# A change to a kernel

A Trainium2 kernel in raw Bass. Each change is traced through the code before it is run; then its result is given, and at the end why.

## The inputs

The reference program's inputs, by name, type and shape:

~~~text
x: float32 [8, 256, 1024]
itok_B_2_6: int32 [8]
itok_B_1_7: int32 [8]
L0_cond_W_gate: float32 [2752, 1024]
L0_cond_W_up: float32 [2752, 1024]
L0_cond_W_down: float32 [1024, 2752]
L0_cond_A_gate: float32 [1, 16, 16, 1024]
L0_cond_B_gate: float32 [1, 16, 2752, 16]
L0_cond_A_up: float32 [1, 16, 16, 1024]
L0_cond_B_up: float32 [1, 16, 2752, 16]
L0_cond_A_down: float32 [1, 16, 16, 2752]
L0_cond_B_down: float32 [1, 16, 1024, 16]
L1_cond_weight: float32 [1024, 1024]
L1_cond_bias: float32 [1024]
L1_cond_lora_a_weights: float32 [8, 16, 1024]
L1_cond_lora_b_weights: float32 [8, 1024, 16]
L1_cond_scaling_factors: float32 [8]
~~~

## The kernel

This version passes the check below. Parts that the changes do not touch are left out, as marked.

~~~python
from contextlib import ExitStack
import concourse.bass as bass
from concourse import mybir
F32 = mybir.dt.float32
F32R = mybir.dt.float32r
ACT = mybir.ActivationFunctionType
ALU = mybir.AluOpType
P = 128
Q = 32
NQ = P // Q
KT = 8
KP = KT // 2
TT = 512
T = 1024
HALVES = 2
RAW = 3
# ... lines 17 to 23 stand in the diff
MOVES = {"P1": "B11", "P2": "B21", "P3": "B22", "P4": "T4", "P5": "T1", "P6": "T2", "P7": "T3"}
PLAIN = 2
REGIONS = ["B11", "B21", "T2", "B22", "T1", "T3", "T4"]
def build(nc, x, l0_index, l1_index, w_gate, w_up, w_down, a_gate, b_gate, a_up, b_up, a_down, b_down,
          w_out, bias_in, a_out, b_out, scale_in, out):
    NB, NS, H = x.shape
    F = w_gate.shape[0]
    R = a_gate.shape[2]
    HQ = H // NQ
    FB = 256
    FULL = F // P
    UNITS = FULL + 1
    ALL = HALVES * UNITS
    HC = P // 2
    BLOCKS = 11
# ... lines 39 to 41 left out
    act_d = nc.dram_tensor("act_scratch", [UNITS, P, HALVES * T], F32, kind="Internal").ap()
    tt_d = nc.dram_tensor("sums_scratch", [4, BLOCKS - 1, P, HALVES * TT], F32, kind="Internal").ap()
    xt_d = nc.dram_tensor("xt_scratch", [KT, P, HALVES * T], F32, kind="Internal").ap()
    with ExitStack() as ctx:
        def sem(name):
            return ctx.enter_context(nc.semaphore(name))
        base = -(-nc.sbuf_base // 64) * 64
        ctx.enter_context(nc.sbuf_tensor("arena", [P, 212832 // 4], F32))
        def at(name, offset, shape, dtype=F32):
            return nc.alloc_sbuf_tensor_at(name, shape, dtype, offset=base + offset)
# ... lines 52 to 62 left out
        p1buf, qbuf, vbuf0, c21buf, s1buf = (at(n, 180224 + 2048 * j, [P, TT]) for j, n in enumerate(
            ("p1buf", "qbuf", "vbuf0", "c21buf", "s1buf")))
        vbuf1 = at("vbuf1", 147456, [P, TT])
        t1buf = at("t1buf", 209632, [P, TT])
        AG = [at(f"AG{p}", 172032 + 4096 * (1 - p), [P, KT, 2, 2, Q], F32R) for p in range(2)]
        Tm = [at("Tm_g", 190464, [96, T], F32R), at("Tm_u", 194560, [96, T], F32R)]
        Bf = [at(f"Bf{j}", 198656 + 2048 * j, [96, 2, 2, P], F32R) for j in range(2)]
# ... lines 70 to 81 stand in the diff
        Wd = at("Wd", 131072, [P, 2, 2, KT, P], F32R)
        act_full = at("act_full", 172032, [P, 2, HALVES * T], F32R)
        act_last = at("act_last", 188416, [P, HALVES * T], F32R)
        stage = [at(f"stage{j}", 114688 + 8192 * j, [P, HALVES * T]) for j in range(2)]
        turned = [at("turned0", 155648, [P, 1024]), at("turned1", 151552, [P, 1024])]
        tw_down = at("tw_down", 114688, [Q, HALVES * T])
        Td = at("Td", 122880, [96, HALVES * T], F32R)
        Bd = [at(f"Bd{p}", 65536 + 4096 * p, [96, KT, P], F32R) for p in range(4)]
# ... lines 90 to 141 left out
            def after(self, name):
                return self.value[name]
# ... lines 144 to 182 left out
        ITEMS = [(U, item, s) for U, s in STAGES for item in USES[s]]
        w_at = {(U, item): n for n, (U, item, _) in enumerate(ITEMS)}
        w_hi, w_lo = sem("w_hi"), sem("w_lo")
        first_full = {"G": sem("first_gate"), "U": sem("first_up")}
# ... lines 187 to 195 left out
        act_stored = [sem(f"act_stored{c}") for c in range(2)]
# ... lines 197 to 201 left out
        t_made, t_stored = ([sem(f"{n}{i + 1}") for i in range(4)] for n in ("t_made", "t_stored"))
# ... lines 203 to 207 left out
        T_OF = {"P2": ("B21", 1, 0), "P1": ("B11", 0, 0), "P3": ("B22", 1, 1), "P7": ("B12", 0, 1)}
        B_STAGES = [(g, name, h) for g in range(2) for name in PRODUCTS for h in range(2)]
        STEPS = GROUP * len(B_STAGES)
        def raw_at_step(q):
# ... lines 212 to 219 left out
                items.append(("D", 8 + (q - 61) // 2, (q - 61) % 2))
            if q in (90, 92):
                items.append(("D", BLOCKS - 1, (q - 90) // 2))
# ... lines 223 to 229 stand in the diff
                h, u = divmod(U, UNITS)
                if u == 0:
                    if h == 1:
                        order += [("x", 1, 6), ("x", 1, 7)]
                    order += [("Ag", h, 1), ("G", U + 1), ("b", h, 0), ("U", U + 1)]
# ... lines 235 to 269 left out
            return 8 if item[0] == "G" and half_tile(item[1]) else 4
# ... lines 271 to 294 left out
        def wait_stage(eng, U, stage):
            eng.wait_ge(pe_a.sem, pe_a.after((U, stage)))
# ... lines 297 to 299 left out
        MOVING = []
# ... lines 301 to 314 left out
        mv_loaded = [sem(f"mv_loaded{j}") for j in range(STAGING)]
        def wait_mv_low(eng, n):
            order = mv_lo_d if mv_by_vector(n) else mv_lo_p
            eng.wait_ge(order.sem, order.after(n))
# ... lines 319 to 358 left out
        T_STAGES = [s for s, (g, name, h) in enumerate(B_STAGES) if name in T_OF]
        tb_added = Order("tb_added", T_STAGES)
# ... lines 361 to 369 left out
        bb = BLOCKS - 1
# ... lines 371 to 376 left out
        pair_of = {s: n % 4 for n, s in enumerate(B_OPEN)}
        before_in_pair = {s: B_OPEN[n - 4] if n >= 4 else None for n, s in enumerate(B_OPEN)}
        T_ORDER = [i for i in RAW_ORDER if i[0] in ("Bd", "Al", "Wo") or i[:2] == ("D", BLOCKS - 1)]
        t_at = {item: n for n, item in enumerate(T_ORDER)}
        MADE = [i for i in T_ORDER if i not in (("Al",), ("Wo", 1))]
        MADE[MADE.index(("Wo", 0)) + 1:MADE.index(("Wo", 0)) + 1] = [("Wo", 1), ("Al",)]
# ... lines 383 to 389 stand in the diff
        last_hi, last_lo = sem("last_hi"), sem("last_lo")
        td_copied, td_before, td_summed, td_masked, td_hi, td_lo = (sem(n) for n in (
            "td_copied", "td_before", "td_summed", "td_masked", "td_hi", "td_lo"))
# ... lines 393 to 410 left out
        def wait_turned(eng, item):
# ... lines 412 to 420 left out
            elif kind == "b":
                eng.wait_ge(b_turned, BLOCKS * item[1] + item[2] + 1)
# ... lines 423 to 428 left out
            else:
                eng.wait_ge(it_turned, t_at[item] + 1)
# ... lines 431 to 469 left out
        def load_first(eng, kind, w):
            rows = w.rearrange("(g i) m -> i g m", i=Q)
            for c in range(NQ):
                eng.dma_start(raw_first[kind][c * Q:(c + 1) * Q, :].rearrange("i (q m) -> i q m", q=NQ),
                              rows[:, 0:2 * NQ:2, c * HQ:(c + 1) * HQ]).then_inc(first_full[kind], 16)
# ... lines 475 to 480 left out
        def store_out(eng, m, c, qs=range(NQ)):
# ... lines 482 to 490 left out
        def _(eng):
# ... lines 492 to 499 left out
            def turn_tile(item):
                kind, U = item
                if U == 0:
                    eng.wait_ge(first_full[kind], NQ * 16)
# ... lines 504 to 520 left out
                V.transpose(dst[:, :, :].rearrange("p k (q i) -> p k q i", q=NQ),
                            src[:, :].rearrange("p (q k i) -> p k q i", q=NQ, k=KT)).then_inc(done, 1)
# ... lines 523 to 531 left out
            def sums(U, which):
# ... lines 533 to 535 left out
                for i in which:
# ... lines 537 to 543 left out
                    elif i == 2:
# ... lines 545 to 547 left out
                        V.tensor_tensor(s2, s1, a11, ALU.subtract).then_inc(s_ready[1], 1)
                    elif i == 3:
                        V.tensor_tensor(s3, a11, a21, ALU.subtract).then_inc(s_ready[2], 1)
                    else:
                        eng.wait_ge(s_ready[1], seven_half(U))
                        V.tensor_tensor(s4, a12, s2, ALU.subtract).then_inc(s_ready[3], 1)
# ... lines 554 to 562 left out
            def turn_x(item):
                kind, h, n = item
                if kind == "x" and h == 0 and n >= 2:
                    first = n // 2 * 2
                    eng.wait_ge(x_first_full[first], NQ * 16)
# ... lines 568 to 614 left out
            def turn_ag(item):
                _, h, p = item
# ... lines 617 to 623 left out
            def turn_b(item):
                _, h, b = item
# ... lines 626 to 713 left out
            def add_v_third(U):
                vb = vbuf_of(U)
                wait_stage(eng, U, "P5")
# ... lines 717 to 789 left out
                turn_tile(("G", U + 1))
# ... lines 791 to 809 left out
                turn_tile(("G", U + 1))
# ... lines 811 to 835 left out
                turn_tile(("G", U + 1))
# ... lines 837 to 845 left out
            def unit(U):
# ... lines 847 to 854 left out
                turn_tile(("G", U + 1))
# ... lines 856 to 876 left out
                if h == 0 and u == FULL - 1:
                    turn_tile(("G", U + 2))
# ... lines 879 to 884 stand in the diff
            def last_unit(U):
                h = U // UNITS
                second_act(U - 1)
                if h == 0:
# ... lines 889 to 891 left out
                    x_low(1, "B21", 0)
                    turn_ag(("Ag", 1, 0))
# ... lines 894 to 905 stand in the diff
                dst = turned[n % 2]
                if n < 2:
                    eng.wait_ge(sw_lo, still_at[0, "P7", 4] + 1)
# ... lines 909 to 915 stand in the diff
                    V.transpose(dst[:, :], src[:, :]).then_inc(it_turned, 1)
                elif item[0] == "Bd":
                    V.transpose(dst[0:Q, :].rearrange("p (i j) -> p j i", j=Q),
                                src[0:Q, :].rearrange("p (b j r) -> p j b r", b=2, r=R)).then_inc(it_turned, 1)
                elif item[0] == "Al":
                    V.transpose(dst[:, :].rearrange("p (k w i) -> p w k i", k=KT, w=4),
                                src[:, :].rearrange("p (w k i) -> p w k i", k=KT, w=4)).then_inc(it_turned, 1)
                else:
                    V.transpose(dst[:, :].rearrange("p (k q i) -> p k q i", k=KT, q=NQ),
                                src[:, :].rearrange("p (q k i) -> p k q i", q=NQ, k=KT)).then_inc(it_turned, 1)
            def turn_down(bb, e):
                src = take(("D", bb, e))
                if bb < 2:
                    eng.wait_ge(spilled, 4 * 16)
                elif bb < 4:
                    wait_stage(eng, ALL - 1, "C")
                elif bb < 6:
                    wait_w_low(eng, ALL - 1, "S")
                    for i in range(4):
                        eng.wait_ge(s_ready[i], (seven if i > 1 else seven_half)(ALL - 1))
                elif bb == 6:
                    eng.wait_ge(act2_done, ALL)
                    for c in range(2):
                        eng.wait_ge(act_stored[c], 16 * ALL)
                        eng.wait_ge(t_stored[2 + c], 16 * HALVES * (BLOCKS - 1))
                elif bb == 7:
                    wait_stage(eng, ALL - 1, "C")
                    eng.wait_ge(act1_done, ALL)
                else:
                    eng.wait_ge(sw_lo, still_at[0, "P7", bb - len(DW)] + 1)
                    eng.wait_ge(sw_sum.sem, sw_sum.after((0, "P7", bb - len(DW))))
                for c in range(2):
                    last = V.transpose(
                        DW[bb % len(DW)][:, c, :, e * 64:(e + 1) * 64].rearrange("p k (q i) -> p q k i", q=2),
                        src[:, :].rearrange("p (q k c i) -> p c q k i", q=2, k=KT, c=2)[:, c])
                last.then_inc(dw_turned.up((bb, e)), 1)
            def down_sum(item):
# ... lines 953 to 958 left out
                elif name == "P6":
                    eng.wait_ge(sw_lo, still_at[g, "P5", j] + 1)
                    eng.wait_ge(sw_sum.sem, sw_sum.after((g, "P5", j)))
                    V.tensor_tensor(a22, a22, a11, ALU.subtract).then_inc(sw_sum.up(item), 1)
                elif name == "P3":
                    eng.wait_ge(sw_lo, still_at[g, "P2", j] + 1)
                    eng.wait_ge(sw_sum.sem, sw_sum.after((g, "P6", j)))
                    V.tensor_tensor(a12, a12, a22, ALU.subtract).then_inc(sw_sum.up(item), 1)
                else:
                    eng.wait_ge(sw_lo, still_at[g, "P1", j] + 1)
                    eng.wait_ge(sw_sum.sem, sw_sum.after((g, "P6", j)))
                    V.tensor_tensor(a11, a11, a21, ALU.subtract).then_inc(sw_sum.up(item), 1)
# ... lines 971 to 987 left out
            def read_t_bank(s):
# ... lines 989 to 993 left out
                if ("t", h, p) in written:
                    eng.wait_ge(tb_added.sem, tb_added.after(written["t", h, p]))
                    V.tensor_tensor(tacc[:, cols], tacc[:, cols], src, ALU.add).then_inc(tb_added.up(s), 1)
                else:
                    V.tensor_copy(tacc[:, cols], src).then_inc(tb_added.up(s), 1)
                written["t", h, p] = s
            def add_residual(item):
                _, pr, k = item
# ... lines 1002 to 1007 left out
            def down_step(q):
                s, banks = banks_at_step(q) if q >= 0 else (0, ())
                for p in banks:
                    read_bank(s, p)
                    if p == 0 and s in T_STAGES:
                        read_t_bank(s)
                for item in raw_at_step(q):
                    if item[0] == "r":
                        add_residual(item)
                for n in range(len(MOVING)):
                    if mv_step(n) == q and mv_by_vector(n):
                        moving_low(n)
                if 0 <= q < STEPS and B_STAGES[q // GROUP][2] == 0:
                    g, name, _ = B_STAGES[q // GROUP]
                    at_ = still_at[g, name, g * GROUP + q % GROUP] + GROUP
                    if at_ < len(STILL) and STILL[at_] in sw_sum.value:
                        down_sum(STILL[at_])
                for item in raw_at_step(q):
                    if item[0] == "D" and item[1] < BLOCKS - 1:
                        turn_down(*item[1:])
                    elif item[0] != "r":
                        turn_item(item)
                for bb in range(1, BLOCKS):
                    if AD_STEP[bb] == q:
# ... lines 1032 to 1043 stand in the diff
                    eng.wait_ge(ad_lo, bb)
                for w in range(4):
                    for q in range(NQ):
                        groups = (slice(q, q + 5 - q // 2 * 2, 4 - q // 2 * 2) if bb == BLOCKS - 1 else
# ... lines 1048 to 1054 stand in the diff
                src = ps[pair_of[s]]
                eng.wait_ge(pe_b.sem, pe_b.after(s))
                if k == "t":
                    eng.wait_ge(td_before, pr + 1)
                    for p in range(2):
                        one, part = tw_down[:, pr * T:][:, p * TT:(p + 1) * TT], src[:, p * TT:(p + 1) * TT]
# ... lines 1061 to 1068 left out
            def td_mask(pr):
                eng.wait_ge(td_summed, 3 * pr + 2)
                eng.wait_ge(b_added.sem, b_added.after((BLOCKS - 1, "t", pr)))
# ... lines 1072 to 1075 left out
            def last_low(pr):
                cols = slice(pr * T, (pr + 1) * T)
                eng.wait_ge(last_hi, pr + 1)
                V.tensor_tensor(act_last[HC:P, cols], stage[1][0:HC, cols], act_last[0:HC, cols].bitcast(F32),
                                ALU.subtract).then_inc(last_lo, 1)
            def td_first(pr):
                cols = slice(pr * T, (pr + 1) * T)
                eng.wait_ge(td_copied, pr + 1)
                V.tensor_tensor(tw_down[:, cols], tw_down[:, cols], tacc[0:Q, cols], ALU.add).then_inc(td_before, 1)
# ... lines 1085 to 1089 left out
            def x1_low(pr, k):
                eng.wait_ge(x1_hi, pr * KT + k + 1)
                V.tensor_tensor(X1lo[pr][:, k, :], acc[pr][:, k, :],
                                X1hi[pr][k // 4][:, k % 4, :].bitcast(F32), ALU.subtract).then_inc(x1_lo_d, 1)
            def last_block():
                for s in B_CLOSE:
                    _, k, pr = s
                    add_down(s)
                    if (k, pr) == ("t", 0):
# ... lines 1099 to 1104 stand in the diff
                        td_low(1, 0)
                        td_low(1, 1)
                    elif (k, pr) in ((1, 0), (3, 0)):
                        bd_low(2 + k // 2)
                    elif (k, pr) == (0, 1):
                        turn_item(("Wo", 0))
# ... lines 1111 to 1114 left out
            def turn_bo(k):
                src = take(("Lb", k))
                if k == 0:
                    eng.wait_ge(pe_b.sem, pe_b.after((BLOCKS - 1, KT - 1, 1)))
# ... lines 1119 to 1121 left out
            def bo_low(k):
                eng.wait_ge(bo_hi, k + 1)
                V.tensor_tensor(Bo[k % 2][2 * Q:3 * Q, :, :], bo_turned[:, :].rearrange("p (w m) -> p w m", w=4),
                                Bo[k % 2][0:Q, :, :].bitcast(F32), ALU.subtract).then_inc(bo_lo, 1)
# ... lines 1126 to 1139 left out
            def out_first(m):
                k, pr = divmod(m, 2)
                if k == 0:
                    eng.wait_ge(bias_loaded, NQ * 16)
# ... lines 1144 to 1151 left out
            def out_turn(m, c):
                k, pr = divmod(m, 2)
                stores = k // 2 * 2 + pr
                if stores:
                    eng.wait_ge(out_stored[c], stores * (NQ * 16))
# ... lines 1157 to 1169 left out
            def last_out(m):
                k, pr = divmod(m, 2)
                eng.wait_ge(co_before, m + 1)
                for c in range(2):
                    one = co[pr][:, k % 2, c * TT:(c + 1) * TT]
                    eng.wait_ge(out_done, m + 1 + c)
                    V.tensor_tensor(one, one, ps[C_PAIRS[m]][:, c * TT:(c + 1) * TT], ALU.add).then_inc(co_done, 1)
# ... lines 1177 to 1206 left out
            turn_tile(("G", 0))
# ... lines 1208 to 1223 left out
                    unit(U)
                else:
                    last_unit(U)
# ... lines 1227 to 1238 stand in the diff
        @block.sync
        def _(sp):
            l0, l1 = {}, {}
            def batch_indices(table, batches):
                found, rows = ((l0, a_gate.shape[1]), (l1, a_out.shape[0]))[table]
                for b in batches:
                    found[b] = sp.value_load(indices[:, table * NB + b:table * NB + b + 1], min_val=0,
                                             max_val=rows - 1)
            def slot(item):
                n = raw_at[item]
                if n >= RAW:
                    wait_turned(sp, RAW_ORDER[n - RAW])
# ... lines 1251 to 1275 left out
            def load_x(item):
                _, h, n = item
# ... lines 1278 to 1289 left out
            def load_ag(item):
                _, h, p = item
# ... lines 1292 to 1294 left out
            def load_b(item):
                _, h, b = item
# ... lines 1297 to 1303 left out
            def load_down(item):
                _, bb, e = item
# ... lines 1306 to 1332 left out
            def load_bo(item):
                k = item[1]
                buf, filled = slot(item)
                for b in range(NB):
                    src = b_out[bass.ds(l1[b], 1), :, :].rearrange("o (c k i) r -> (o k) i c r", c=NQ, k=KT)[k]
                    sp.dma_start(buf[0:Q, 0:512].rearrange("i (p c b r) -> i p c b r", p=4, c=NQ, b=2)[
                        :, b // 2, :, b % 2, :], src).then_inc(filled, 16)
            def load_ad(bb):
                if bb == 0:
# ... lines 1342 to 1352 stand in the diff
                sp.wait_ge(sw_lo, still_at[1, "P7", 8 + t] + 1)
                for c in range(2):
# ... lines 1355 to 1384 stand in the diff
                    elif item[0] == "Bd":
# ... lines 1386 to 1392 stand in the diff
                    load_stage(0)
                    load_stage(1)
            in_steps = [item for q in range(-3, STEPS) for item in raw_at_step(q)]
            for item in RAW_ORDER:
                kind = item[0]
                if kind == "G":
# ... lines 1399 to 1408 left out
                elif item == ("Ag", 0, 0):
                    sp.wait_ge(indices_loaded, 2 * 16)
# ... lines 1411 to 1415 left out
                elif kind == "b":
                    load_b(item)
                    if item == ("b", 0, 3):
                        batch_indices(1, range(NB))
                        for b in range(NB):
                            factor = scale_in.rearrange("(n o) -> n o", o=1)[bass.ds(l1[b], 1), :]
                            sp.dma_start(scale_row[:, b:b + 1], factor.to_broadcast([Q, 1]),
                                         allow_slow_non_contiguous=True).then_inc(scale_loaded, 16)
                elif item in in_steps:
                    continue
                elif kind == "D":
# ... lines 1427 to 1432 stand in the diff
                elif kind == "Bd":
                    load_bd(item)
# ... lines 1435 to 1441 left out
            for c in range(2):
                sp.wait_ge(out_stored[c], KT * NQ * 16)
        @block.scalar
        def _(eng):
# ... lines 1446 to 1455 left out
            def w_high(U, item):
# ... lines 1457 to 1459 left out
                if n >= RING:
                    earlier, _, stage_ = ITEMS[n - RING]
                    wait_stage(eng, earlier, stage_)
# ... lines 1463 to 1470 left out
                src, hi, _ = w_places(U, item)
# ... lines 1472 to 1521 left out
            def store_act(U):
                h, u = divmod(U, UNITS)
                rows = slice(0, HC if half_tile(U) else P)
                for c, (done, buf) in enumerate(((act1_done, c21buf), (act2_done, vbuf_of(U)))):
                    eng.wait_ge(done, U + 1)
                    eng.dma_start(act_d[u, rows, h * T + c * TT:h * T + (c + 1) * TT], buf[rows, :]
                                  ).then_inc(act_stored[c], 16)
            def store_t(U, i):
                h, u = divmod(U, UNITS)
                eng.wait_ge(t_made[i], h * (BLOCKS - 1) + u // 2 + 1)
                eng.dma_start(tt_d[i, u // 2, :, h * TT:(h + 1) * TT], (t1buf, t1buf, vbuf0, c21buf)[i][:, :]
                              ).then_inc(t_stored[i], 16)
# ... lines 1534 to 1537 left out
            def b_high(U):
                u = U % UNITS
                eng.wait_ge(b_turned, U // UNITS * BLOCKS + u // 2 + 1)
                if U >= 2:
                    wait_stage(eng, *last_stage(U - 2))
                for w in range(2):
                    if u == FULL:
                        A.activation(Bf[u % 2][:, w, :, (1 - w) * HC:(2 - w) * HC], zeros[:, :, :], ACT.Copy)
                    for r in range(2):
                        rows = slice(r * Q, (r + 1) * Q)
                        src, home, _ = b_places(u, w, slice(w * Q, (w + 1) * Q), rows, rows)
                        last = A.activation(home, src, ACT.Copy)
                last.then_inc(bf_hi, 1)
            def t_copy(h, p):
                wait_stage(eng, h * UNITS, f"A{p}")
                if h == 1:
                    for c in range(2):
                        eng.wait_ge(act_stored[c], 16 * UNITS)
# ... lines 1556 to 1658 left out
            def last_unit(U):
                h = U // UNITS
                if h == 1:
                    silu_second(U - 1)
                copy_p1(U)
                if h == 0:
# ... lines 1665 to 1680 stand in the diff
                    wait_step(eng, MOVING[n - T_RING][0])
                else:
                    wait_stage(eng, ALL - 2, "P7")
                A.activation(Tr[n % T_RING][:, 0, :], st[n % STAGING][:, :], ACT.Copy).then_inc(mv_hi, 1)
            def still_high(item):
# ... lines 1686 to 1691 left out
                else:
                    wait_stage(eng, ALL - 2, "P4")
# ... lines 1694 to 1708 left out
            def item_high(item):
                eng.wait_ge(it_turned, t_at[item] + 1)
# ... lines 1711 to 1718 left out
                else:
                    eng.wait_ge(pe_b.sem, pe_b.after((BLOCKS - 1, KT - 1, 1)))
                for g in range(2):
                    src, hi, _ = item_places(item, g)
                    A.activation(hi, src, ACT.Copy).then_inc(it_hi.up((item, g)), 1)
            def down_step(q):
# ... lines 1725 to 1731 stand in the diff
                for bb in range(1, BLOCKS):
                    if q == (AD_STEP[bb] + 1 if bb < BLOCKS - 1 else STEPS - 3):
                        ad_high(bb)
                if q == 94:
                    item_high(("D", BLOCKS - 1, 0))
                    item_high(("D", BLOCKS - 1, 1))
                if q in (STEPS - 7, STEPS - 6):
# ... lines 1739 to 1744 stand in the diff
                src = turned[t_at["Bd", p] % 2][0:Q, :].rearrange("p (q k i) -> p q k i", q=NQ, k=KT)
                for r in range(2):
                    last = A.activation(Bd[p][r * Q:(r + 1) * Q, :, :].rearrange("p k (q i) -> p q k i", q=NQ),
                                        src, ACT.Copy)
                last.then_inc(it_hi.up((("Bd", p), 0)), 1)
            def ad_high(bb):
                eng.wait_ge(ad_turned, bb + 1)
                if bb >= GROUP:
                    wait_step(eng, GROUP * B_STAGES.index(((bb - GROUP) // GROUP, "P7", 1)) + bb % GROUP)
                else:
                    wait_stage(eng, ALL - 2, "P4")
                    eng.wait_ge(x_hi.sem, x_hi.after((1, "T4", 1)))
                    eng.wait_ge(x_lo_d.sem, x_lo_d.after((1, "T4", 1)))
# ... lines 1758 to 1764 stand in the diff
                for p in range(2):
                    cols = slice(pr * T + p * TT, pr * T + (p + 1) * TT)
                    eng.wait_ge(td_masked, 2 * pr + p + 1)
# ... lines 1768 to 1770 left out
            def x1_high(pr, k):
                eng.wait_ge(b_added.sem, b_added.after((BLOCKS - 1, k, pr)))
                if pr == 0 and k < 4:
                    wait_step(eng, STEPS - 1)
                elif pr == 0:
                    eng.wait_ge(pe_b.sem, pe_b.after((BLOCKS - 1, "t", 1)))
                else:
                    eng.wait_ge(pe_b.sem, pe_b.after((BLOCKS - 1, KT - 1, 1)))
                A.activation(X1hi[pr][k // 4][:, k % 4, :], acc[pr][:, k, :], ACT.Copy).then_inc(x1_hi, 1)
            def bo_high(k):
# ... lines 1781 to 1783 left out
                else:
                    eng.wait_ge(pe_b.sem, pe_b.after((BLOCKS - 1, KT - 1, 1)))
# ... lines 1786 to 1820 left out
                    last_unit(U)
            silu_second(ALL - 1)
# ... lines 1823 to 1832 stand in the diff
            bd_high(3)
            for k in range(1, 6):
# ... lines 1835 to 1863 left out
            for c in range(2):
                eng.wait_ge(out_stored[c], KT * NQ * 16)
        @block.gpsimd
        def _(eng):
            G = nc.gpsimd
# ... lines 1869 to 1876 left out
            eng.affine_select(out=parity[:, :, 0], in_=parity[:, :, 0], compare_op=ALU.is_ge, fill=0.0,
                              base=R - 1, pattern=[[0, 4]], channel_multiplier=-1).then_inc(pick_set, 1)
            eng.affine_select(out=parity[:, :, 1], in_=parity[:, :, 1], compare_op=ALU.is_ge, fill=0.0,
                              base=-R, pattern=[[0, 4]], channel_multiplier=1).then_inc(pick_set, 1)
            eng.wait_ge(pick_set, 3)
            G.tensor_scalar(pick_half[:, :], pick[:, :], 0.5, None, ALU.mult).then_inc(pick_ready, 1)
            made = [0]
            def w_low(U, item):
# ... lines 1885 to 1889 left out
                G.tensor_tensor(low, src, hi.bitcast(F32), ALU.subtract).then_inc(w_lo, 1)
            def x_low(h, name, kq):
                eng.wait_ge(x_hi.sem, x_hi.after((h, name, kq)))
                G.tensor_tensor(x_home(name, kq, 1), x_source(name, kq), x_home(name, kq, 0).bitcast(F32),
                                ALU.subtract).then_inc(x_lo_p.up((h, name, kq)), 1)
            def ag_low(h, p):
                eng.wait_ge(ag_hi, 2 * h + p + 1)
                G.tensor_tensor(AG[p][:, :, :, 1, :], ts[:, :].rearrange("p (k w r) -> p k w r", k=KT, w=2),
                                AG[p][:, :, :, 0, :].bitcast(F32), ALU.subtract).then_inc(ag_lo, 1)
# ... lines 1899 to 1926 left out
            def still_low(item):
                src, slot = still_places(item)
                eng.wait_ge(sw_hi, still_at[item] + 1)
                G.tensor_tensor(slot[:, 1, :, :], src, slot[:, 0, :, :].bitcast(F32), ALU.subtract
                                ).then_inc(sw_lo, 1)
            def full_low(pr):
                cols = slice(pr * T, (pr + 1) * T)
# ... lines 1934 to 1944 stand in the diff
                for bb in range(1, BLOCKS):
                    if q == (AD_STEP[bb] + 1 if bb < BLOCKS - 1 else STEPS - 3):
                        ad_low(bb)
                if q == 94:
                    item_low(("D", BLOCKS - 1, 0))
                    item_low(("D", BLOCKS - 1, 1))
                if q in (STEPS - 7, STEPS - 6):
                    full_low(q - STEPS + 7)
            def item_low(item):
                for g in range(2):
                    eng.wait_ge(it_hi.sem, it_hi.after((item, g)))
# ... lines 1956 to 1958 left out
            def ad_low(bb):
                eng.wait_ge(ad_hi, bb + 1)
                G.tensor_tensor(Ad[bb % GROUP][:, :, :, 1, :], Ad_turned[:, :, :, :],
                                Ad[bb % GROUP][:, :, :, 0, :].bitcast(F32), ALU.subtract).then_inc(ad_lo, 1)
            def x1_low(pr, k):
                eng.wait_ge(x1_hi, pr * KT + k + 1)
                G.tensor_tensor(X1lo[pr][:, k, :], acc[pr][:, k, :],
                                X1hi[pr][k // 4][:, k % 4, :].bitcast(F32), ALU.subtract).then_inc(x1_lo_p, 1)
# ... lines 1967 to 1985 left out
                    w_low(U + 1, "A11")
                    w_low(U + 1, "A12")
# ... lines 1988 to 1993 stand in the diff
            item_low(("Wo", 1))
            item_low(("Al",))
            for k in range(0, KT, 2):
                x1_low(1, k)
            eng.wait_ge(scale_loaded, NB * 16)
            G.tensor_tensor(pick_scale[:, :], scale_row[:, :], pick[:, :], ALU.mult).then_inc(pick_ready, 1)
# ... lines 2000 to 2002 left out
        def _(eng):
# ... lines 2004 to 2197 left out
            def down_step(q):
                s, j = divmod(q, GROUP)
                g, name, h = B_STAGES[s]
                block_ = g * GROUP + j
                n = mv_at[q, B_USES[name]]
                slot, moving = Sr[j], Tr[n % T_RING]
                eng.wait_ge(sw_lo, still_at[g, name, block_] + 1)
                wait_mv_low(eng, n)
                for p in range(4):
                    if j == 0 and before_in_bank[s, p] is not None:
                        wait_bank_read(eng, *before_in_bank[s, p])
                    elif j == 0 and bank_of(s, p) < 4:
                        eng.wait_ge(silu1_done, ALL - 1)
                        eng.wait_ge(c21_done, seven(ALL - 1))
                        eng.wait_ge(c12_done, seven(ALL - 1))
                        eng.wait_ge(c22d_done, seven(ALL - 1))
                    elif j == 0 and bank_of(s, p) < 6:
                        eng.wait_ge(act1_done, ALL)
                    elif j == 0:
                        eng.wait_ge(v_done, seven_half(ALL - 1))
                    for wl, xl in THREE:
                        last = matmul(bank_b(bank_of(s, p)), slot[:, wl, p, :], moving[:, xl, :],
                                      start=(j == 0 and (wl, xl) == (0, 0)),
                                      stop=(j == GROUP - 1 and (wl, xl) == (1, 0)))
                    if j == GROUP - 1:
                        last.then_inc(pe_s.up(("bank", s, p)), 1)
                if name in T_OF:
                    source, c, p = T_OF[name]
                    n = mv_at[q, source]
                    wait_mv_low(eng, n)
                    eng.wait_ge(ad_lo, block_ + 1)
                    if j == 0 and s == T_STAGES[0]:
                        eng.wait_ge(c22d_done, seven(ALL - 1))
                    elif j == 0:
                        eng.wait_ge(tb_added.sem, tb_added.after(T_STAGES[T_STAGES.index(s) - 1]))
                    for l in range(2):
                        last = matmul(bank_b(7)[0:2 * Q, :],
                                      Ad[block_ % GROUP][:, c, 2 * h + p, :, :].rearrange("p l r -> p (l r)"),
                                      Tr[n % T_RING][:, l, :], start=(j == 0 and l == 0),
                                      stop=(j == GROUP - 1 and l == 1))
                    if j == GROUP - 1:
                        last.then_inc(pe_s.up(("t", s)), 1)
                if j < GROUP - 1:
                    last.then_inc(pe_s.up(("step", q)), 1)
            def open_pair(s):
                earlier = before_in_pair[s]
                if earlier is not None:
                    eng.wait_ge(b_added.sem, b_added.after(earlier))
                else:
                    for n in (2 * pair_of[s], 2 * pair_of[s] + 1):
                        if n < 7:
                            wait_bank_read(eng, *bank_user[n])
                        else:
                            eng.wait_ge(tb_added.sem, tb_added.after(T_STAGES[-1]))
# ... lines 2252 to 2255 left out
            def down_tile(dst, s):
                _, k, pr = s
# ... lines 2258 to 2263 left out
                for wl in range(2):
                    for p in range(2):
                        matmul(dst[:, tok(p)], Wd[:, 1, wl, k, :], act_last[:, pr * T:][:, tok(p)])
# ... lines 2267 to 2273 stand in the diff
                    last = matmul(dst[:, tok(p)], Bd[2 * pr + p][:, k, :], Td[:, pr * T:][:, tok(p)], stop=True)
                last.then_inc(pe_b.up(s), 1)
            def t_down(s):
                bb, _, pr = s
                dst = open_pair(s)
                eng.wait_ge(ad_lo, bb + 1)
# ... lines 2280 to 2290 left out
            def last_block(bb):
# ... lines 2292 to 2294 left out
                for s in B_OPEN:
                    _, k, pr = s
# ... lines 2297 to 2299 left out
                        continue
                    dst = open_pair(s)
# ... lines 2302 to 2311 stand in the diff
                k, pr = divmod(m, 2)
                dst = ps[C_PAIRS[m]]
# ... lines 2314 to 2321 left out
                else:
                    eng.wait_ge(co_done, {3: 1, 5: 2}.get(m, m - 3))
# ... lines 2324 to 2408 left out
~~~

## The check

Each version is built for the chip and then run in the instruction-level simulator with its race detector on. The run must end, and the outputs must be finite and agree with the reference within bounds. A version can fail by a data race, a semaphore race, a deadlock, NaN or inf, wrong values, a read of memory that it has not written, or a refusal by the build. The simulator fills memory that was never written with NaN and refuses most reads of bytes that still belong to an earlier tile.

## Change 1, to the kernel above

~~~diff
--- before.py
+++ after.py
@@ -17,7 +17,7 @@
 RING = 4
 GROUP = 5
 T_RING = 4
-STAGING = 4
+STAGING = 5
 USES = {"P1": ["A11"], "P2": ["A12"], "P3": ["S4"], "P4": ["A22"], "P5": ["S1"], "P6": ["S2"], "P7": ["S3"],
         "N": ["N"], "C": ["S"], "D": [], "A0": [], "A1": [], "E11": [], "E21": [], "E12": [], "E22": [],
         "c1": ["A11"], "c": ["A12"], "d1": ["A21"], "d": ["A22"]}
@@ -70,12 +70,12 @@
         ts = at("ts", 202752, [P, 512])
         tw = at("tw", 180224, [Q, 2, 2, TT])
         acc = [at(f"acc{j}", 32768 * j, [P, KT, T]) for j in range(2)]
-        st = [at(f"st{j}", 65536 + 2048 * j, [P, TT]) for j in range(STAGING)]
+        st = [at(f"st{j}", 65536 + 2048 * j if j < 4 else 209632, [P, TT]) for j in range(STAGING)]
         Tr = [at(f"Tr{j}", 73728 + 4096 * j, [P, 2, TT], F32R) for j in range(T_RING)]
         Sr = [at(f"Sr{j}", 90112 + 4096 * j, [P, 2, 4, P], F32R) for j in range(GROUP)]
         DW = [at(f"DW{j}", o, [P, 2, KT, P]) for j, o in enumerate(
             (114688, 122880, 131072, 139264, 151552, 172032, 180224, 188416))]
-        Ad_raw = at("Ad_raw", 147456, [P, FB])
+        Ad_raw = [at(f"Ad_raw{j}", o, [P, FB]) for j, o in enumerate((147456, 211680))]
         Ad_turned = at("Ad_turned", 147456 + 1024, [P, 2, 4, Q])
         Ad = [at(f"Ad{j}", o, [P, 2, 4, 2, Q], F32R) for j, o in enumerate((110592, 112640, 149504, 204800, 206848))]
         tacc = at("tacc", 196608, [2 * Q, HALVES * T])
@@ -223,7 +223,7 @@
             if q in (96, 98):
                 items.append(("Bd", (q - 96) // 2))
             return items
-        AD_STEP = {1: 3, 2: 5, 3: 7, 4: 9, 5: 68, 6: 70, 7: 72, 8: 74, 9: 76, 10: 100}
+        AD_STEP = {1: 1, 2: 4, 3: 7, 4: 9, 5: 68, 6: 70, 7: 72, 8: 74, 9: 76, 10: 100}
         def raw_order():
             order = [("x", 0, 0), ("x", 0, 1), ("Ag", 0, 0)]
             for U in range(ALL):
@@ -383,7 +383,7 @@
         it_turned = sem("it_turned")
         it_hi = Order("it_hi", [(i, g) for i in MADE for g in range(1 if i[0] == "Bd" else 2)])
         it_lo = Order("it_lo", [i for i in MADE if i[0] != "Bd"])
-        bd_lo = sem("bd_lo")
+        bd_lo, bd_lo2 = sem("bd_lo"), sem("bd_lo2")
         ad_loaded, ad_turned, ad_hi, ad_lo = (sem(n) for n in ("ad_loaded", "ad_turned", "ad_hi", "ad_lo"))
         stage_loaded = [sem(f"stage_loaded{j}") for j in range(2)]
         full_hi, full_lo = sem("full_hi"), sem("full_lo")
@@ -879,6 +879,8 @@
                 if h == 1 and u == FULL - 1:
                     turn_down(0, 0)
                 add_c12(U)
+                if h == 1 and u == FULL - 1:
+                    turn_ad(0)
                 if h == 0 and u == FULL - 1:
                     turn_x(("x", 1, 4))
                     turn_x(("x", 1, 5))
@@ -894,12 +896,10 @@
                     half_tile_first(U)
                 else:
                     turn_down(0, 1)
+                    turn_down(1, 0)
                     half_tile_first(U)
-                    turn_ad(0)
+                    turn_down(1, 1)
                 half_tile_second(U)
-                if h == 1:
-                    turn_down(1, 0)
-                    turn_down(1, 1)
             def turn_item(item):
                 n = t_at[item]
                 src = take(item)
@@ -909,7 +909,7 @@
                 else:
                     earlier = T_ORDER[n - 2]
                     if earlier[0] == "Bd":
-                        eng.wait_ge(bd_lo, earlier[1] + 1)
+                        eng.wait_ge(*((bd_lo, earlier[1] + 1) if earlier[1] < 2 else (bd_lo2, earlier[1] - 1)))
                     else:
                         eng.wait_ge(it_lo.sem, it_lo.after(earlier))
                 if item[0] == "D":
@@ -1032,12 +1032,14 @@
                         turn_ad(bb)
                 if q in (STEPS - 3, STEPS - 2):
                     last_low(q - STEPS + 3)
+                if q == STEPS - 1:
+                    td_first(0)
             def bd_low(p):
                 eng.wait_ge(it_hi.sem, it_hi.after((("Bd", p), 0)))
                 V.tensor_tensor(Bd[p][2 * Q:3 * Q, :, :].rearrange("p k (q i) -> p q k i", q=NQ),
                                 turned[t_at["Bd", p] % 2][0:Q, :].rearrange("p (q k i) -> p q k i", q=NQ, k=KT),
                                 Bd[p][0:Q, :, :].rearrange("p k (q i) -> p q k i", q=NQ).bitcast(F32),
-                                ALU.subtract).then_inc(bd_lo, 1)
+                                ALU.subtract).then_inc(bd_lo2, 1)
             def turn_ad(bb):
                 eng.wait_ge(ad_loaded, (bb + 1) * NB * 16)
                 if bb > 0:
@@ -1048,7 +1050,7 @@
                                   slice(2 * q, 2 * q + 2))
                         last = V.transpose(
                             Ad_turned[q * Q:(q + 1) * Q, :, w, :],
-                            Ad_raw[w * Q:(w + 1) * Q, :].rearrange("p (z i) -> p z i", i=Q)[:, groups, :])
+                            Ad_raw[bb % 2][w * Q:(w + 1) * Q, :].rearrange("p (z i) -> p z i", i=Q)[:, groups, :])
                 last.then_inc(ad_turned, 1)
             def add_down(s):
                 bb, k, pr = s
@@ -1099,6 +1101,9 @@
                         td_mask(0)
                         td_low(0, 0)
                         td_low(0, 1)
+                        td_first(1)
+                        for p in range(2, 4):
+                            turn_item(("Bd", p))
                     elif (k, pr) == (5, 0):
                         td_mask(1)
                     elif (k, pr) == (6, 0):
@@ -1227,12 +1232,6 @@
             second_act(ALL - 1)
             for q in range(-3, STEPS + 3):
                 down_step(q)
-            for pr in range(2):
-                td_first(pr)
-            for p in range(2):
-                bd_low(p)
-            for p in range(2, 4):
-                turn_item(("Bd", p))
             last_block()
             out_phase()
             assert consumed[0] == len(RAW_ORDER)
@@ -1342,11 +1341,11 @@
                     sp.wait_ge(act_stored[1], 16 * (ALL - 2))
                     for i in (1, 2):
                         sp.wait_ge(t_made[i], HALVES * (BLOCKS - 1))
-                else:
-                    sp.wait_ge(ad_turned, bb)
+                elif bb > 1:
+                    sp.wait_ge(ad_turned, bb - 1)
                 features = FB if bb < BLOCKS - 1 else P + HC
                 for b in range(NB):
-                    sp.dma_start(Ad_raw[b * R:(b + 1) * R, 0:features],
+                    sp.dma_start(Ad_raw[bb % 2][b * R:(b + 1) * R, 0:features],
                                  a_down[0, bass.ds(l0[b], 1), :, bb * FB:bb * FB + features].rearrange(
                                      "o r m -> (o r) m")).then_inc(ad_loaded, 16)
             def load_stage(t):
@@ -1355,30 +1354,12 @@
                     sp.wait_ge(act_stored[c], 16 * ALL)
                 rows = P if t == 0 else HC
                 sp.dma_start(stage[t][0:rows, :], act_d[FULL - 1 + t, 0:rows, :]).then_inc(stage_loaded[t], 16)
-            def load_moving(n):
-                _, name, j, h = MOVING[n]
-                if n >= STAGING:
-                    wait_mv_low(sp, n - STAGING)
-                else:
-                    wait_stage(sp, ALL - 2, "P5")
-                if name[0] == "B":
-                    t, c = 2 * j + int(name[1]) - 1, int(name[2]) - 1
-                    sp.wait_ge(act_stored[c], 16 * (h * UNITS + t + 1))
-                    src = act_d[t, :, h * T + c * TT:h * T + (c + 1) * TT]
-                else:
-                    i = int(name[1]) - 1
-                    sp.wait_ge(t_stored[i], 16 * (h * (BLOCKS - 1) + j + 1))
-                    src = tt_d[i, j, :, h * TT:(h + 1) * TT]
-                sp.dma_start(st[n % STAGING][:, :], src).then_inc(mv_loaded[n % STAGING], 16)
             def load_residual(item):
                 _, pr, k = item
                 buf, filled = slot(item)
                 sp.wait_ge(spilled, 4 * 16)
                 sp.dma_start(buf[:, :], xt_d[k, :, pr * T:(pr + 1) * T]).then_inc(filled, 16)
             def down_step(q):
-                for n, moving in enumerate(MOVING):
-                    if moving[0] == q + 6:
-                        load_moving(n)
                 for item in raw_at_step(q + 4):
                     if item[0] == "D":
                         load_down(item)
@@ -1386,7 +1367,7 @@
                         load_bd(item)
                     else:
                         load_residual(item)
-                for bb in range(1, BLOCKS):
+                for bb in range(2, BLOCKS):
                     if AD_STEP[bb] == q + 4:
                         load_ad(bb)
                 if q == STEPS - 11:
@@ -1427,6 +1408,7 @@
                     load_down(item)
                     if item == ("D", 0, 0):
                         load_ad(0)
+                        load_ad(1)
                     elif item == ("D", 1, 1):
                         for q in range(-9, STEPS):
                             down_step(q)
@@ -1665,16 +1647,36 @@
                     silu_second(U - 1)
                     w_high(U + 1, "A11")
                     x_high(1, "B11", 0)
+                else:
+                    for n in range(STAGING - 1):
+                        load_moving(n)
+                    ad_high(0)
                 store_act(U - 1)
+                if h == 1:
+                    down_step(-3)
                 silu_first(U)
                 if h == 0:
                     w_high(U + 1, "A12")
                     x_high(1, "B21", 0)
                     w_high(U + 1, "A21")
                     w_high(U + 1, "A22")
-                else:
-                    ad_high(0)
-                    down_step(-3)
+            def load_moving(n):
+                _, name, j, h = MOVING[n]
+                if n >= STAGING:
+                    wait_mv_low(eng, n - STAGING)
+                elif n < 4:
+                    wait_stage(eng, ALL - 2, "P5")
+                else:
+                    eng.wait_ge(t_stored[1], 16 * HALVES * (BLOCKS - 1))
+                if name[0] == "B":
+                    t, c = 2 * j + int(name[1]) - 1, int(name[2]) - 1
+                    eng.wait_ge(act_stored[c], 16 * (h * UNITS + t + 1))
+                    src = act_d[t, :, h * T + c * TT:h * T + (c + 1) * TT]
+                else:
+                    i = int(name[1]) - 1
+                    eng.wait_ge(t_stored[i], 16 * (h * (BLOCKS - 1) + j + 1))
+                    src = tt_d[i, j, :, h * TT:(h + 1) * TT]
+                eng.dma_start(st[n % STAGING][:, :], src).then_inc(mv_loaded[n % STAGING], 16)
             def moving_high(n):
                 eng.wait_ge(mv_loaded[n % STAGING], 16 * (n // STAGING + 1))
                 if n >= T_RING:
@@ -1725,7 +1727,9 @@
                 for n in range(len(MOVING)):
                     if mv_step(n) == q:
                         moving_high(n)
-                for n in {-3: (0, 1), -1: (2,), 0: (3,), 1: (4,)}.get(q, ()):
+                        if n + STAGING - 1 < len(MOVING):
+                            load_moving(n + STAGING - 1)
+                for n in {-3: (0,), -2: (1,), -1: (2,), 0: (3,), 1: (4,)}.get(q, ()):
                     still_high(STILL[n])
                 if still_for(q - 1) is not None:
                     still_high(still_for(q - 1))
@@ -1739,6 +1743,8 @@
                     full_high(q - STEPS + 7)
                 if q in (STEPS - 5, STEPS - 4):
                     last_high(q - STEPS + 5)
+                if q == STEPS - 3:
+                    td_copy(0)
             def bd_high(p):
                 eng.wait_ge(it_turned, t_at["Bd", p] + 1)
                 wait_step(eng, STEPS - 1)
@@ -1758,7 +1764,7 @@
                 A.activation(Ad[bb % GROUP][:, :, :, 0, :], Ad_turned[:, :, :, :], ACT.Copy).then_inc(ad_hi, 1)
             def td_copy(pr):
                 cols = slice(pr * T, (pr + 1) * T)
-                eng.wait_ge(tb_added.sem, tb_added.after(T_STAGES[-1]))
+                eng.wait_ge(tb_added.sem, tb_added.after(T_STAGES[pr - 2]))
                 eng.wait_ge(full_lo, 2)
                 A.activation(tw_down[:, cols], tacc[Q:2 * Q, cols], ACT.Copy).then_inc(td_copied, 1)
             def td_high(pr):
@@ -1823,10 +1829,9 @@
             store_act(ALL - 1)
             for q in range(-2, STEPS):
                 down_step(q)
-            td_copy(0)
-            td_copy(1)
             bd_high(0)
             bd_high(1)
+            td_copy(1)
             td_high(0)
             bd_high(2)
             x1_high(0, 0)
@@ -1934,11 +1939,17 @@
                 eng.wait_ge(full_hi, pr + 1)
                 G.tensor_tensor(act_full[:, 1, cols], stage[0][:, cols], act_full[:, 0, cols].bitcast(F32),
                                 ALU.subtract).then_inc(full_lo, 1)
+            def bd_low(p):
+                eng.wait_ge(it_hi.sem, it_hi.after((("Bd", p), 0)))
+                G.tensor_tensor(Bd[p][2 * Q:3 * Q, :, :].rearrange("p k (q i) -> p q k i", q=NQ),
+                                turned[t_at["Bd", p] % 2][0:Q, :].rearrange("p (q k i) -> p q k i", q=NQ, k=KT),
+                                Bd[p][0:Q, :, :].rearrange("p k (q i) -> p q k i", q=NQ).bitcast(F32),
+                                ALU.subtract).then_inc(bd_lo, 1)
             def down_step(q):
                 for n in range(len(MOVING)):
                     if mv_step(n) == q and not mv_by_vector(n):
                         moving_low(n)
-                for n in {-3: (0, 1), -1: (2,), 0: (3,), 1: (4,)}.get(q, ()):
+                for n in {-3: (0,), -2: (1,), -1: (2,), 0: (3,), 1: (4,)}.get(q, ()):
                     still_low(STILL[n])
                 if still_for(q - 1) is not None:
                     still_low(still_for(q - 1))
@@ -1988,6 +1999,8 @@
             ad_low(0)
             for q in range(-3, STEPS):
                 down_step(q)
+            bd_low(0)
+            bd_low(1)
             for k in range(KT):
                 x1_low(0, k)
             item_low(("Wo", 0))
@@ -2267,7 +2280,7 @@
             def down_adapter(s):
                 bb, k, pr = s
                 dst = ps[pair_of[s]]
-                eng.wait_ge(bd_lo, 2 * pr + 2)
+                eng.wait_ge((bd_lo, bd_lo2)[pr], 2)
                 for p in range(2):
                     if k == 0:
                         eng.wait_ge(td_lo, 2 * pr + p + 1)
@@ -2302,10 +2315,10 @@
                     down_tile(dst, s)
                     down_half_tile(dst, s)
                     waiting.append(s)
-                    if (k, pr) in ((0, 0), (1, 0)):
+                    if pr == 0 and k < 3:
                         continue
                     down_adapter(waiting.pop(0))
-                    if (k, pr) == (3, 0):
+                    if pr == 0 and k < 5:
                         down_adapter(waiting.pop(0))
                 down_adapter(waiting.pop(0))
             def out_products(m):
~~~

### Trace

1. Hunks in order.
- STAGING becomes 5, and st[4] sits at 209632.
- `Ad_raw` becomes two buffers, 147456 and 211680.
- `AD_STEP` 1 and 2 become 1 and 4.
- `bd_lo2` is added beside `bd_lo`.
- DVE: `turn_ad(0)` moves into unit FULL-1 of half 1, and `turn_down(1, 0)` and `turn_down(1, 1)` move around the half tile.
- `turn_item` waits on a split Bd semaphore.
- `td_first(0)` moves to STEPS-1. DVE `bd_low` increments `bd_lo2`. `turn_ad` reads `Ad_raw[bb % 2]`.
- `last_block` gains `td_first(1)` and the turns of Bd 2 and 3.
- SP: `load_ad` waits `ad_turned` one block later and only for bb > 1. `load_ad(1)` follows `load_ad(0)`. `load_moving` leaves SP.
- ACT: `load_moving`, `ad_high(0)`, `down_step(-3)`, `td_copy` and the still order move.
- Pool: `bd_low(0)` and `bd_low(1)` are added.
- PE: `bd_lo` is split, and the adapter delay becomes three tiles.

2. Space. st[4] covers 209632 to 211680, exactly t1buf. Ad_raw[1] is 256 x 4 = 1024 bytes, 211680 to 212704, against an arena of 212832. It fits. Whether a small constant lies there is in lines left out, so it cannot be tested.

3. Does st[4] overwrite t1buf while it is in use? `load_moving(4)` waits `t_stored[1]` for 16 x 2 x 10 = 320, which is every T2 store. A later reader of t1buf could be the instruction that makes T4. The ACT stream issues the T stores through `store_t`, each with a wait on `t_made[i]`. The block-9 T work belongs to tiles 18 and 19, ahead of tile 20 and the half tile. The calls themselves are left out, but nothing printed breaks this order.

4. The staging ring. After `moving_high(n)`, ACT issues load n+4, whose slot is (n-1) mod 5. It waits for the low part of n-1. At n=0 it is load 4, which takes the t_stored branch. At n=1 it is load 5, slot 0, waiting for low 0. The high read of n-1 precedes its low part. `mv_loaded` is one semaphore per slot, waited at 16(n//5+1), and the next load into a slot is issued only after the previous one was consumed. The ring holds.

5. `load_ad` and `turn_ad`. Before: load bb waited `ad_turned >= bb`, so the data of bb-1 had been waited for and read before any DMA of bb was issued. Now SP runs:
`load_ad(0)` then `load_ad(1)`,
and the branch is `elif bb > 1: sp.wait_ge(ad_turned, bb - 1)`. For bb=1 there is no wait at all.
Both loads end in `.then_inc(ad_loaded, 16)`, NB DMAs each. The file slices 4 batch groups (w in range(4)), so NB=4.

6. Can `turn_ad(0)` pass on the wrong increments? It waits `ad_loaded >= (0 + 1) * NB * 16` = 64. Eight DMAs can be in flight, worth 128 in all. Three whole DMAs of block 0 plus one of block 1, or partial engine counts of all eight, also reach 64. The Trainium skill's DMA page says a DMA adds its 16 one engine at a time, that completion is not FIFO per issuing engine, and that two DMAs in flight on one semaphore let a wait pass early. Issue from one SP queue therefore gives these increments no order.

7. Is there some other wait between them? SP's value loads and DMA starts in `load_ad(1)` involve no semaphore. DVE waits only on `ad_loaded` ahead of its transposes of Ad_raw[0], and the `bb > 0` wait does not apply. Nothing closes this.

8. A middle trip. Load 2 waits `ad_turned >= 1`, which says only that block 0 was turned. `turn_ad(1)` waits `ad_loaded >= 128`. Load 1 (64 to 128) and load 2 (128 to 192) can both be open, so load 2's increments can satisfy it. For bb=10, load 10 waits 9 and `turn_ad(9)` waits 640, which has the same shape. The second buffer protects bytes against overwriting: load 2 into Ad_raw[0] follows `turn_ad(0)`. The shared count has no such protection.

9. Ad_turned and Ad. `turn_ad(bb)` still waits `ad_lo >= bb`, so the single Ad_turned is safe. Block 1 is turned at step 1, its high is at step 2, and block 2 is turned at step 4. `load_ad(0)` keeps its waits on `act_stored[1]` and `t_made`, so vbuf1's region is free by those lines even with the earlier turn. No cycle shows.

10. td chain. `td_copy(0)` waits `T_STAGES[-2]`, the h=0 stage of the last product, which by DVE order covers all pr=0 adds, and `full_lo` 2, which frees stage[0] under tw_down. `td_first(0)` waits `td_copied` 1. `td_first(1)` waits 2, which ACT gives after `bd_high(1)`. The order is sound.

11. Bd chain. Pool raises `bd_lo` twice for Bd 0 and 1, and DVE raises `bd_lo2` twice for 2 and 3. Each semaphore has one incrementing engine. `turn_item(("Bd", 2))` waits `bd_lo` 1, and `(bd_lo, bd_lo2)[pr]` at 2 matches. Pool operands are SBUF only, so the bar on PSUM does not touch them.

12. PE delay. The waiting list is 0,1,2 after k=2. At k=3 two leave, at k=4 two leave, and one tile is left over, as before. If ("t", 1) opened before (3, 0), pair reuse could need (0, 0) closed first. B_OPEN is in lines left out, so a cycle is possible there but not shown.

13. Weighing. The one fault that printed lines establish is the shared `ad_loaded` count with two blocks in flight, first met at `turn_ad(0)` and again at later blocks. It exists on every schedule as an ambiguous wait, and an early read of Ad_raw would be its consequence. The race detector is expected to report the semaphore. The PE order and the hidden constants are weaker doubts.

Verdict before the run: it fails with a semaphore race (chance of passing: 14 in 100).

### Result

The version failed with a semaphore race.

~~~text
SemaphoreRace: DVE (I-2941) waits for semaphore $183 ad_loaded >= 128, which can be met by SP (I-5863) (incremented it to 16), SP (I-5864) (incremented it to 32), SP (I-5865) (incremented it to 48), SP (I-5866) (incremented it to 64), SP (I-5867) (incremented it to 80), SP (I-5868) (incremented it to 96), SP (I-5869) (incremented it to 112), SP (I-5870) (incremented it to 128) and also by SP (I-5875) (incremented it to 144), SP (I-5880) (incremented it to 160), SP (I-5885) (incremented it to 176), SP (I-5890) (incremented it to 192), SP (I-5895) (incremented it to 208), SP (I-5900) (incremented it to 224), SP (I-5905) (incremented it to 240), SP (I-5910) (incremented it to 256): on hardware the wait may pass after either.
~~~

## Trying a fix

Steps 5 to 8 found it. The message's eight DMAs per load make NB 8: DVE's 128 is `turn_ad(0)`, met by `load_ad(0)` (16 to 128) or by `load_ad(1)` (144 to 256). Each `Ad_raw` buffer needs its own count, which also mends later blocks.

~~~diff
--- before.py
+++ after.py
@@ -385,5 +385,6 @@
         it_lo = Order("it_lo", [i for i in MADE if i[0] != "Bd"])
         bd_lo, bd_lo2 = sem("bd_lo"), sem("bd_lo2")
-        ad_loaded, ad_turned, ad_hi, ad_lo = (sem(n) for n in ("ad_loaded", "ad_turned", "ad_hi", "ad_lo"))
+        ad_loaded = [sem(f"ad_loaded{j}") for j in range(2)]
+        ad_turned, ad_hi, ad_lo = (sem(n) for n in ("ad_turned", "ad_hi", "ad_lo"))
         stage_loaded = [sem(f"stage_loaded{j}") for j in range(2)]
         full_hi, full_lo = sem("full_hi"), sem("full_lo")
@@ -1042,5 +1043,5 @@
                                 ALU.subtract).then_inc(bd_lo2, 1)
             def turn_ad(bb):
-                eng.wait_ge(ad_loaded, (bb + 1) * NB * 16)
+                eng.wait_ge(ad_loaded[bb % 2], (bb // 2 + 1) * NB * 16)
                 if bb > 0:
                     eng.wait_ge(ad_lo, bb)
@@ -1348,5 +1349,5 @@
                     sp.dma_start(Ad_raw[bb % 2][b * R:(b + 1) * R, 0:features],
                                  a_down[0, bass.ds(l0[b], 1), :, bb * FB:bb * FB + features].rearrange(
-                                     "o r m -> (o r) m")).then_inc(ad_loaded, 16)
+                                     "o r m -> (o r) m")).then_inc(ad_loaded[bb % 2], 16)
             def load_stage(t):
                 sp.wait_ge(sw_lo, still_at[1, "P7", 8 + t] + 1)
~~~

Load bb waits for `ad_turned` at bb - 1, so the next load on the same semaphore follows the turn that waited for block bb - 2. Counts are 128 per load, up to 768 for even blocks and 640 for odd ones. One more semaphore is taken. The main risk is a second fault that the first hid, in the moved staging loads, the earlier turns or the PE order; the printed waits speak against it. Chance of passing: 72 in 100.

The patched version passed the check.

The pass bears out the shared count: each load of 128 now has its own semaphore until its turn has waited. The patch cures the fault and gives up only one more semaphore; the overlap stays, and no like place shows. The forecast's "the printed waits speak against it" is too strong for the PE order, since `B_OPEN` is left out. The patched version was not run on a chip, and no run tested a hunk alone.

## Why change 1 failed

The deciding rule is in the Trainium skill's DMA page: the engines that carry a DMA finish independently, so two DMAs in flight on one semaphore can let a wait pass early. In the passing kernel `sp.wait_ge(ad_turned, bb)` ordered every load after the first behind the wait on the previous block's count. On a chip (not run) DVE could transpose part of `Ad_raw[0]` before it landed, so harm is possible.

The trace in hindsight. Steps 5 to 7 decided it.

False numbers:
- Step 5, "so NB=4": the message shows 8, and `b // 2` filling `p=4` in `load_bo` agrees.
- Step 6, "= 64" and "Eight DMAs can be in flight, worth 128 in all": 128, and sixteen worth 256. Its "Three whole DMAs of block 0 plus one of block 1" falls short.
- Step 8, "`ad_loaded >= 128`", "(64 to 128)", "(128 to 192)" and "waits 640": 256, 128 to 256, 256 to 384, and 1280.

Step 7's "involve no semaphore" holds for waits only: each DMA of `load_ad(1)` increments `ad_loaded`.

Steps 2, 3, 10 and 12 leaned on left-out lines. The patched version's pass settles in the simulator the doubts on constants, t1buf and the PE order.

To carry over. When a load gains a second buffer and may be issued before the previous block's consumer has waited, check that its completion semaphore is split per buffer too, or that its increments are ordered after those which the consumer's wait counts. Take the DMA count per block from the loop that issues the DMAs, not from the consumer's slicing loop.
